# Reordered instruction streams on ScalarE, TensorE and VectorE in the raw-Bass GNN and FFN kernel: first-pair steps unrolled, last-pair steps rearranged, message and edge-validity steps moved in the node phase

A Trainium2 kernel in raw Bass, reviewed for correctness before it was run.

## The reference

~~~python
import numpy as np
import jax
import jax.numpy as jnp
def _softmax(x, axis=-1):
    return jax.nn.softmax(x, axis=axis)
def _gelu(x):
    return jax.nn.gelu(x, approximate=True)
def _silu(x):
    return jax.nn.silu(x)
def _sigmoid(x):
    return jax.nn.sigmoid(x)
def _layernorm(x, axis=-1, eps=1e-05):
    m = jnp.mean(x, axis=axis, keepdims=True)
    v = jnp.var(x, axis=axis, keepdims=True)
    return (x - m) / jnp.sqrt(v + eps)
def _scatter_add(tgt, idx, src, axis=0):
    return tgt.at[idx].add(src)
def _segment_sum(src, seg, n):
    return jax.ops.segment_sum(src, seg, n)
kernel_name = 'mk_gnn_ffn_d1_gnn_r8_e90bd3'
def setup_inputs(seed: int=0):
    np.random.seed(seed)
    _w = jnp.asarray
    def _rec_inputs():
        import jax
        import jax.numpy as jnp
        _gk = jax.random.key(seed)
        x = -8.776e-05 + 1 * jax.random.normal(jax.random.fold_in(_gk, 1), (1250, 512), jnp.float32)
        src = jax.random.randint(jax.random.fold_in(_gk, 2), (20000,), 0, 1250, jnp.int32)
        dst = jax.random.randint(jax.random.fold_in(_gk, 3), (20000,), 0, 1250, jnp.int32)
        _o = jnp.argsort(dst, stable=True)
        src = src[_o]
        dst = dst[_o]
        return (x, src, dst)
    x, src, dst = _rec_inputs()
    def _L0_gnn_setup():
        import jax, jax.numpy as jnp
        import numpy as np
        N_NODES = 1250
        N_EDGES = 20000
        DIM = 512
        LN_EPS = 1e-05
        key = jax.random.key(seed)
        ks = jax.random.split(key, 6)
        scale = 1.0 / np.sqrt(DIM)
        h = jax.random.normal(ks[0], (N_NODES, DIM), dtype=jnp.float32)
        edge_index = jax.random.randint(ks[1], (2, N_EDGES), 0, N_NODES, dtype=jnp.int32)
        W_self = jax.random.normal(ks[2], (DIM, DIM), dtype=jnp.float32) * scale
        b_self = jnp.zeros((DIM,), dtype=jnp.float32)
        W_neigh = jax.random.normal(ks[3], (DIM, DIM), dtype=jnp.float32) * scale
        b_neigh = jnp.zeros((DIM,), dtype=jnp.float32)
        ln_gamma = jnp.ones((DIM,), dtype=jnp.float32)
        ln_beta = jnp.zeros((DIM,), dtype=jnp.float32)
        return {'h': h, 'edge_index': edge_index, 'W_self': W_self, 'b_self': b_self, 'W_neigh': W_neigh, 'b_neigh': b_neigh, 'ln_gamma': ln_gamma, 'ln_beta': ln_beta}
    _L0_gnn_all = _L0_gnn_setup()
    _L0_gnn_in = {k: v for k, v in _L0_gnn_all.items() if k in ('W_self', 'b_self', 'W_neigh', 'b_neigh', 'ln_gamma', 'ln_beta')}
    del _L0_gnn_all
    def _L0_ffn_setup():
        import jax, jax.numpy as jnp
        import numpy as np
        E = 64
        K = 2
        CAP = 512
        H = 512
        FFN = 256
        B, S = (8, 512)
        key = jax.random.key(seed)
        ks = jax.random.split(key, 6)
        hidden_states = jax.random.normal(ks[0], (B, S, H), dtype=jnp.float32)
        router_w = jax.random.normal(ks[1], (E, H), dtype=jnp.float32) * (0.01 / np.sqrt(H))
        w1 = jax.random.normal(ks[2], (FFN, H), dtype=jnp.float32) * (1.0 / np.sqrt(H))
        b1 = jnp.zeros((FFN,), dtype=jnp.float32)
        w2 = jax.random.normal(ks[3], (H, FFN), dtype=jnp.float32) * (1.0 / np.sqrt(FFN))
        b2 = jnp.zeros((H,), dtype=jnp.float32)
        return {'hidden_states': hidden_states, 'router_w': router_w, 'w1': w1, 'b1': b1, 'w2': w2, 'b2': b2}
    _L0_ffn_all = _L0_ffn_setup()
    _L0_ffn_in = {k: v for k, v in _L0_ffn_all.items() if k in ('router_w', 'w1', 'b1', 'w2', 'b2')}
    del _L0_ffn_all
    return {'x': x, 'src': src, 'dst': dst, 'L0_gnn_W_self': _L0_gnn_in['W_self'], 'L0_gnn_b_self': _L0_gnn_in['b_self'], 'L0_gnn_W_neigh': _L0_gnn_in['W_neigh'], 'L0_gnn_b_neigh': _L0_gnn_in['b_neigh'], 'L0_gnn_ln_gamma': _L0_gnn_in['ln_gamma'], 'L0_gnn_ln_beta': _L0_gnn_in['ln_beta'], 'L0_ffn_router_w': _L0_ffn_in['router_w'], 'L0_ffn_w1': _L0_ffn_in['w1'], 'L0_ffn_b1': _L0_ffn_in['b1'], 'L0_ffn_w2': _L0_ffn_in['w2'], 'L0_ffn_b2': _L0_ffn_in['b2']}
def reference(x, src, dst, L0_gnn_W_self, L0_gnn_b_self, L0_gnn_W_neigh, L0_gnn_b_neigh, L0_gnn_ln_gamma, L0_gnn_ln_beta, L0_ffn_router_w, L0_ffn_w1, L0_ffn_b1, L0_ffn_w2, L0_ffn_b2):
    import jax
    import jax.numpy as jnp
    def _L0_gnn_ref(h, edge_index, W_self, b_self, W_neigh, b_neigh, ln_gamma, ln_beta):
        import jax, jax.numpy as jnp
        import numpy as np
        N_NODES = 1250
        N_EDGES = 20000
        DIM = 512
        LN_EPS = 1e-05
        n = h.shape[0]
        src = edge_index[0]
        dst = edge_index[1]
        msg = h[dst] @ W_neigh.T + b_neigh
        neigh = jax.ops.segment_sum(msg, src, num_segments=n)
        deg = jax.ops.segment_sum(jnp.ones(src.shape, h.dtype), src, num_segments=n)
        deg = jnp.maximum(deg, 1.0)
        neigh = neigh / deg[:, None]
        out = jax.nn.relu(h @ W_self.T + b_self + neigh)
        x = h + out
        mean = jnp.mean(x, axis=-1, keepdims=True)
        var = jnp.mean(jnp.square(x - mean), axis=-1, keepdims=True)
        return (x - mean) * jax.lax.rsqrt(var + LN_EPS) * ln_gamma + ln_beta
    def _L0_ffn_ref(hidden_states, router_w, w1, b1, w2, b2):
        import jax, jax.numpy as jnp
        import numpy as np
        E = 64
        K = 2
        CAP = 512
        H = 512
        FFN = 256
        B, S = (8, 512)
        orig_shape = hidden_states.shape
        x = hidden_states.reshape(-1, orig_shape[-1])
        T = x.shape[0]
        N = T * K
        logits = jnp.einsum('th,eh->te', x, router_w)
        probs_full = jax.nn.softmax(logits, axis=-1)
        probs, idx = jax.lax.top_k(probs_full, K)
        flat_e = idx.reshape(-1)
        flat_p = probs.reshape(-1)
        order = jnp.argsort(flat_e, stable=True)
        sorted_e = flat_e[order]
        counts = jnp.zeros((E,), jnp.int32).at[flat_e].add(1)
        offsets = jnp.concatenate([jnp.zeros((1,), jnp.int32), jnp.cumsum(counts)[:-1]])
        pos = jnp.arange(N, dtype=jnp.int32) - offsets[sorted_e]
        keep = pos < CAP
        slot = sorted_e * CAP + jnp.minimum(pos, CAP - 1)
        dest = jnp.where(keep, slot, E * CAP)
        tok = order // K
        buf = jnp.zeros((E * CAP + 1, x.shape[-1]), x.dtype).at[dest].set(x[tok])
        buf = buf[:-1]
        h = jax.nn.gelu(jnp.einsum('nh,fh->nf', buf, w1) + b1, approximate=False)
        y = jnp.einsum('nf,hf->nh', h, w2) + b2
        gate = jnp.where(keep, flat_p[order], 0.0)
        contrib = y[jnp.minimum(slot, E * CAP - 1)] * gate[:, None]
        out = jnp.zeros_like(x).at[tok].add(contrib)
        return out.reshape(orig_shape)
    edge_index = jnp.stack([src, dst])
    x = x + _L0_gnn_ref(_layernorm(x, axis=-1), edge_index, L0_gnn_W_self, L0_gnn_b_self, L0_gnn_W_neigh, L0_gnn_b_neigh, L0_gnn_ln_gamma, L0_gnn_ln_beta)
    x = x + _L0_ffn_ref(_layernorm(x, axis=-1)[None], L0_ffn_router_w, L0_ffn_w1, L0_ffn_b1, L0_ffn_w2, L0_ffn_b2)[0]
    return x
_drawn_inputs = setup_inputs
def setup_inputs(seed=0):
    import zlib
    import numpy as np
    out = dict(_drawn_inputs(seed))
    spreads = {'L0_gnn_b_self': (0.0, 0.1),
     'L0_gnn_b_neigh': (0.0, 0.1),
     'L0_gnn_ln_gamma': (1.0, 0.2),
     'L0_gnn_ln_beta': (0.0, 0.1),
     'L0_ffn_b1': (0.0, 0.8),
     'L0_ffn_b2': (0.0, 2.0)}
    factors = {'L0_ffn_router_w': 8.0, 'L0_ffn_w1': 5.804, 'L0_ffn_w2': 5.23}
    for name, (base, spread) in spreads.items():
        noise = np.random.default_rng([zlib.crc32(name.encode()), seed]).standard_normal(out[name].shape)
        drawn = base * np.exp(spread * noise) if base else spread * noise
        out[name] = jnp.asarray(drawn.astype(out[name].dtype))
    for name, factor in factors.items():
        out[name] = (out[name] * factor).astype(out[name].dtype)
    return out
~~~

## The kernel before

This version passed the check below.

Parts that the change does not touch are left out, as marked.

~~~python
import numpy as np
import concourse.bass as bass
from concourse import mybir
from contextlib import ExitStack
N_NODES, N_EDGES, DIM, FFN, EXPERTS, CAPACITY = 1250, 20000, 512, 256, 64, 512
LN_EPS = 1e-5
ROWS = 125
TILES = N_NODES // ROWS
PAIRS = TILES // 2
KC = DIM // 128
FC = FFN // 128
GROUP = 12
PARTS = 10
PART = N_NODES // PARTS
HOT_ROWS = GROUP * PARTS
PER_TILE = -(-ROWS // GROUP)
GROUPS = TILES * PER_TILE
DUOS = GROUPS // 2
QUADS = -(-GROUPS // 4)
QUAD_COLS = 4 * PART
HOT_SLOTS = 6
STAGE_SLOTS = 4
BEFORE = [0, 0, 1, 2, 1, 2, 1, 2, 2, 1]
AFTER = [0, 2, 2, 2, 2, 2, 2, 2, 2, 0]
HIDDEN_STEPS = [slice(0, 2 * ROWS)] * (PAIRS - 1) + [slice(0, ROWS), slice(ROWS, 2 * ROWS)]
BIAS_ROWS = 24
ALIGN = 8
WINDOW = 256
WCHUNKS = WINDOW // 128
STARTS = N_EDGES // ALIGN - WINDOW // ALIGN + 1
SAMPLES = N_EDGES // ALIGN // ROWS
ECHUNKS = N_EDGES // ROWS
ROUND = 1.5 * 2 ** 23
SRC_PARTS = [(0, 500), (500, 500), (1000, 250)]
SH, SW, SG, SF = 64.0, 256.0, 64.0, 16.0
def gnn_ffn(nc, x, windows, src, dst, w_neigh_t, w_self_t, biases, gamma, beta,
            router_t, w1_t, b1, w2_t, counts, out):
    f32, f16, i32, u32 = mybir.dt.float32, mybir.dt.float16, mybir.dt.int32, mybir.dt.uint32
    ALU, ACT, AX = mybir.AluOpType, mybir.ActivationFunctionType, mybir.AxisListType
    counts_dram = counts[:, :]
    rows_dram = counts[:, :].rearrange("g (d n) -> (g d) n", d=GROUP)
    def quad_groups(m):
        return range(4 * m, min(4 * m + 4, GROUPS))
    with ExitStack() as ctx:
        def sb(name, shape, dt=f32):
            return ctx.enter_context(nc.sbuf_tensor(name, shape, dt))
        def bank(name):
            return ctx.enter_context(nc.psum_tensor(name, [128, 512], f32))
        def sem(name):
            return ctx.enter_context(nc.semaphore(name))
# ... lines 51 to 187 left out
        xn_done, inv_deg_done, centred_done = sem("xn_done"), sem("inv_deg_done"), sem("centred_done")
        xT_made, xT_hi_done, xT_lo_done = sem("xT_made"), sem("xT_hi_done"), sem("xT_lo_done")
        logits_made, logits_read, shifted_done, exp_done = (sem("logits_made"), sem("logits_read"),
                                                           sem("shifted_done"), sem("exp_done"))
        probs_done, best_done, chosen_p_done = sem("probs_done"), sem("best_done"), sem("chosen_p_done")
# ... lines 193 to 203 left out
        def _(sp):
# ... lines 205 to 228 left out
            for m in range(QUADS):
                groups = quad_groups(m)
                sp.wait_ge(counts_staged, m + 1)
                sp.dma_start(counts_dram[groups.start:groups.stop].rearrange("g (p n) -> p g n", p=HOT_ROWS),
                             count_stage[:, m % STAGE_SLOTS, 0:PART * len(groups)].rearrange("p (g n) -> p g n", g=len(groups)))\
                    .then_inc(counts_written[m % STAGE_SLOTS], 16)
                while tile < TILES and (4 * m >= PER_TILE * (tile + 1) or m == QUADS - 1):
                    for n in range(PER_TILE * tile // 4, (PER_TILE * (tile + 1) - 1) // 4 + 1):
                        sp.wait_ge(counts_written[n % STAGE_SLOTS], 16 * (n // STAGE_SLOTS + 1))
# ... lines 238 to 298 left out
        def _(act):
# ... lines 300 to 324 left out
                cols = PART * len(quad_groups(m))
                act.wait_ge(counts_made, m + 1)
                if m >= STAGE_SLOTS:
                    act.wait_ge(counts_written[m % STAGE_SLOTS], 16 * (m // STAGE_SLOTS))
                act.activation(count_stage[:, m % STAGE_SLOTS, 0:cols], p_A[m % 2][0:HOT_ROWS, 0:cols], ACT.Copy)\
                    .then_inc(counts_staged, 1)
            m = 0
            for t in range(TILES):
                act.wait_ge(g_made, t + 1)
                act.activation(g_hi[:, t, :], p_G[0:ROWS, :], ACT.Copy, scale=SG / (SH * SW)).then_inc(g_hi_done, 1)
                for _ in range(BEFORE[t]):
                    stage_counts(m)
                    m += 1
                if t + 1 < TILES:
                    turned_high_h(t + 1)
                act.wait_ge(s_made, t + 1)
                act.activation(s_all[:, t, :], p_S[0:ROWS, :], ACT.Copy, scale=1.0 / (SH * SW)).then_inc(s_done, 1)
                for _ in range(AFTER[t]):
                    stage_counts(m)
                    m += 1
                if t == 1:
                    act.wait_ge(w1_in, 32)
                    split_hi(w1_raw[:], w1_hi[:])
                if t == 2:
                    act.wait_ge(wr_in, 16)
                    split_hi(wr_raw[:], wr_hi[:])
                if t == 3:
                    act.wait_ge(w2_in, 16)
                    split_hi(w2_raw[:], w2_hi[:])
            def turned_high(i):
                act.wait_ge(xT_made, i + 1)
                if i >= 2:
                    act.wait_ge(hid_made, i // 2)
                act.activation(xT_hi[:, :, i % 2, :], p_T[:, 0:KC * ROWS].rearrange("p (k n) -> p k n", k=KC),
                               ACT.Copy, scale=SH).then_inc(xT_hi_done, 1)
            def sum_squares(i, mean_sem, of, neg_mean, square, to, done):
                act.wait_ge(mean_sem, i + 1)
                act.activation(square[:, i % 2, :], of, ACT.Square, bias=neg_mean[:, i % 2, :],
                               accum_out=to[:, i % 2, :]).then_inc(done, 1)
            def squares_1(i):
                sum_squares(i, mean1_done, x1[:, i % 2, :], neg_mean1, square1, squares1, squares1_done)
            def squares_2(i):
                sum_squares(i, mean2_done, x_all[:, i, :], neg_mean2, square2, squares2, squares2_done)
            def exponentials(j):
                act.wait_ge(shifted_done, j + 1)
                act.activation(expd[:, :, :], shifted[:, :, :], ACT.Exp).then_inc(exp_done, 1)
            def gelus(n):
                tok = HIDDEN_STEPS[n]
                act.wait_ge(hid_made, n + 1)
                if n >= 1:
                    act.wait_ge(hid_done, n)
                for f in range(FC):
                    ins = act.activation(hid[:, f, tok], p_H[n][:, 2 * ROWS * f + tok.start:2 * ROWS * f + tok.stop],
                                         ACT.Gelu, bias=b1_col[:, f:f + 1], scale=1.0 / (SH * SW))
                ins.then_inc(gelu_done, 1)
            squares_1(0)
            squares_2(0)
            squares_1(1)
            turned_high(0)
            squares_2(1)
            squares_1(2)
            for j in range(PAIRS - 1):
                b = 2 * j
                if j >= 2:
                    turned_high(b)
                squares_2(b + 2)
                turned_high(b + 1)
                squares_1(b + 3)
                exponentials(j)
                if b + 4 < TILES:
                    squares_2(b + 3)
                    if j == 0:
                        turned_high(b + 2)
                        gelus(j)
                    squares_1(b + 4)
                if j >= 1:
                    gelus(j)
            squares_2(TILES - 1)
            turned_high(TILES - 2)
            turned_high(TILES - 1)
            exponentials(PAIRS - 1)
            gelus(PAIRS - 1)
            gelus(PAIRS)
        @block.tensor
        def _(pe):
            def products(bank_ap, pairs_, n_chunks, made, bias_pair=None):
                for k in range(n_chunks):
                    for m, (a, b) in enumerate(pairs_):
                        ins = pe.matmul(bank_ap, a(k), b(k), start=(k == 0 and m == 0),
                                        stop=(k == n_chunks - 1 and m == len(pairs_) - 1 and bias_pair is None))
                if bias_pair is not None:
                    ins = pe.matmul(bank_ap, *bias_pair, start=False, stop=True)
                if made is not None:
                    ins.then_inc(made, 1)
            def turn_h(t):
                pe.wait_ge(h_done, t + 1)
                if t >= 1:
                    pe.wait_ge(hT_lo_done, t)
                for k in range(KC):
                    ins = pe.transpose(p_T[:, ROWS * k:ROWS * (k + 1)], h_all[:, t, 128 * k:128 * (k + 1)],
                                       ident[0:ROWS, 0:ROWS])
                ins.then_inc(hT_made, 1)
            def h_times(t, w_hi, w_lo, n, bank_, made, first_lo=None):
                to = bank_[0:ROWS, :]
                for k in range(KC):
                    if first_lo is not None:
                        pe.wait_ge(w_lo_done, first_lo + k + 1)
                    pe.matmul(to, hT_hi[:, t % 2, k, :], w_hi[:, k, :], start=(k == 0), stop=False)
                    pe.matmul(to, hT_hi[:, t % 2, k, :], w_lo[:, k, :], start=False, stop=False)
                    pe.matmul(to, hT_lo[:, t % 2, k, :], w_hi[:, k, :], start=False, stop=False)
                if first_lo == 0:
                    pe.wait_ge(bias_scales_done, 2)
# ... lines 437 to 479 left out
                ins.then_inc(deg_made, 1)
            pe.wait_ge(const_done, 4)
            for k in range(SAMPLES):
                pe.wait_ge(below_done, 1 + k // (SAMPLES // 2))
                ins = pe.matmul(p_R[0:GROUPS, 0:1], below[:, :, k], ones[:, 0:1], start=(k == 0), stop=(k == SAMPLES - 1))
            ins.then_inc(start_counted, 1)
            turn_h(0)
            m = 0
            for t in range(TILES):
                if t >= 4:
                    part_degrees(t - 4)
                pe.wait_ge(hT_lo_done, t + 1)
                if t >= 1:
                    pe.wait_ge(g_lo_done, t)
                h_times(t, wn_hi, wn_lo, 0, p_G, g_made, 0 if t == 0 else None)
                for _ in range(BEFORE[t]):
                    count(m)
                    m += 1
                if t == 0:
                    pe.wait_ge(win_f_done, 1)
                    for n in range(2 * WCHUNKS):
                        kind, c = divmod(n, WCHUNKS)
                        ins = pe.transpose(p_R[:, GROUPS * n:GROUPS * (n + 1)], win[:, kind, 128 * c:128 * (c + 1)],
                                           ident[0:GROUPS, 0:GROUPS])
                    ins.then_inc(edges_turned, 1)
                if t + 1 < TILES:
                    turn_h(t + 1)
                if t >= 1:
                    pe.wait_ge(s_done, t)
                h_times(t, ws_hi, ws_lo, 1, p_S, s_made, KC if t == 0 else None)
                for _ in range(AFTER[t]):
                    count(m)
                    m += 1
                if t == 1:
                    pe.wait_ge(n_valid_done, 1)
                    pe.matmul(p_P[0:1, 0:1], n_valid[:, :], onesf[:, :], start=True, stop=True).then_inc(missed_counted, 1)
            for b in range(TILES - 4, TILES - 1):
                part_degrees(b)
            pe.wait_ge(w_lo_done, 2 * KC + 3)
            pe.wait_ge(bias_scales_done, 2)
            pe.wait_ge(const_done, 10)
            pe.wait_ge(missed_done, 1)
            n_missed = pe.value_load(missed[0:1, 0:1], min_val=0, max_val=N_EDGES)
            with pe.If(n_missed > 0):
                general_counts()
            def neighbours(i):
                src_tile = slice(ROWS * i, ROWS * (i + 1))
                if i == 0:
                    pe.wait_ge(g_lo_done, TILES)
                if i == 1:
                    pe.wait_ge(s_done, TILES)
                if i >= 2:
                    pe.wait_ge(neigh_read, i - 1)
                for b in range(TILES):
                    if i == 0 and b == TILES - 1:
                        pe.wait_ge(counts_in[b], 16)
                    pe.matmul(p_N[i % 2][0:ROWS, :], adj[:, b, src_tile], g_hi[:, b, :], start=(b == 0), stop=False)
                    ins = pe.matmul(p_N[i % 2][0:ROWS, :], adj[:, b, src_tile], g_lo[:, b, :], start=False,
                                    stop=(b == TILES - 1))
                ins.then_inc(neigh_made, 1)
            def turn_xn(i):
                pe.wait_ge(xn_done, i + 1)
                if i >= 1:
                    pe.wait_ge(xT_lo_done, i)
                for k in range(KC):
                    ins = pe.transpose(p_T[:, ROWS * k:ROWS * (k + 1)], xn[:, i % 2, 128 * k:128 * (k + 1)],
                                       ident[0:ROWS, 0:ROWS])
                ins.then_inc(xT_made, 1)
            def route(j):
                pe.wait_ge(xT_lo_done, 2 * j + 2)
                if j >= 1:
                    pe.wait_ge(logits_read, j)
                for u in range(2):
                    products(p_R[0:ROWS, EXPERTS * u:EXPERTS * (u + 1)],
                             [(lambda k: xT_hi[:, k, u, :], lambda k: wr_hi[:, k, :]),
                              (lambda k: xT_hi[:, k, u, :], lambda k: wr_lo[:, k, :]),
                              (lambda k: xT_lo[:, k, u, :], lambda k: wr_hi[:, k, :])], KC,
                             logits_made if u == 1 else None)
            def hidden(n):
                tok = HIDDEN_STEPS[n]
                used = slice(tok.start // ROWS, tok.stop // ROWS)
                if n == PAIRS:
                    pe.wait_ge(neigh_read, TILES - 1)
                elif n >= 1:
                    pe.wait_ge(gelu_done, n)
                for f in range(FC):
                    cols = slice(128 * f, 128 * (f + 1))
                    products(p_H[n][:, 2 * ROWS * f + tok.start:2 * ROWS * f + tok.stop],
                             [(lambda k: w1_hi[:, k, cols], lambda k: xT_hi[:, k, used, :]),
                              (lambda k: w1_hi[:, k, cols], lambda k: xT_lo[:, k, used, :]),
                              (lambda k: w1_lo[:, k, cols], lambda k: xT_hi[:, k, used, :])], KC,
                             hid_made if f == FC - 1 else None)
            def positions(j):
                pe.wait_ge(chosen_done, j + 1)
                if j >= 1:
                    pe.wait_ge(sum_done, j)
                    pe.wait_ge(gate_done, j)
                for u in range(2):
                    to = p_P[0:ROWS, EXPERTS * u:EXPERTS * (u + 1)]
                    pe.matmul(to, ones[:, :], chosen_sum[:, :], start=True, stop=False)
                    if u == 1:
                        pe.matmul(to, ones[:, :], chosen[:, 0, :], start=False, stop=False)
                    ins = pe.matmul(to, earlier[:, :], chosen[:, u, :], start=False, stop=True)
                ins.then_inc(pos_made, 1)
            def ffn_out(i):
                u = i % 2
                pe.wait_ge(hid_done, i // 2 + 1 if i < TILES - 1 else PAIRS + 1)
                if i == 1:
                    pe.wait_ge(deg_read, 1)
                if i >= 2:
                    pe.wait_ge(out_done, i - 1)
                tok = slice(ROWS * u, ROWS * (u + 1))
                products(p_Y[u][0:ROWS, :], [(lambda k: hid_hi[:, k, tok], lambda k: w2_hi[:, k, :]),
                                          (lambda k: hid_hi[:, k, tok], lambda k: w2_lo[:, k, :]),
                                          (lambda k: hid_lo[:, k, tok], lambda k: w2_hi[:, k, :])], FC, y_made,
                         (sf_rows[:, :], bias[:, 2, :]))
            neighbours(0)
            part_degrees(TILES - 1)
            neighbours(1)
            neighbours(2)
            for j in range(PAIRS - 1):
                b, c = 2 * j, 2 * (j - 1)
                turn_xn(b)
                neighbours(b + 3)
                turn_xn(b + 1)
                if j == 0:
                    neighbours(b + 4)
                else:
                    positions(j - 1)
                    ffn_out(c)
                route(j)
                if j > 0 and b + 4 < TILES:
                    neighbours(b + 4)
                hidden(j)
                if j >= 1:
                    ffn_out(c + 1)
            turn_xn(TILES - 2)
            ffn_out(TILES - 4)
            turn_xn(TILES - 1)
            positions(PAIRS - 2)
            ffn_out(TILES - 3)
            route(PAIRS - 1)
            hidden(PAIRS - 1)
            hidden(PAIRS)
            ffn_out(TILES - 2)
            positions(PAIRS - 1)
            ffn_out(TILES - 1)
        @block.vector
        def _(dve):
            steps = [0]
            def chain(ins):
                steps[0] += 1
                ins.then_inc(dve_step, 1)
                dve.wait_ge(dve_step, steps[0])
            def ts(o, i, s1, s2, op0, op1=None):
                return dve.tensor_scalar(o, i, s1, s2, op0) if op1 is None else dve.tensor_scalar(o, i, s1, s2, op0, op1)
            def stt(o, i0, s, i1, op0, op1):
                return dve.scalar_tensor_tensor(out=o, in0=i0, scalar=s, in1=i1, op0=op0, op1=op1)
            def statistics(src_ap, st, m, done):
                chain(dve.bn_stats(st, src_ap))
                dve.bn_aggr(m, st).then_inc(done, 1)
            def stats_x(t):
                dve.wait_ge(x_in[t], 16)
                if t >= 2:
                    dve.wait_ge(rstd_done, t - 1)
                    dve.wait_ge(h_done, t - 1)
                statistics(x_all[:, t, :], stats[:, t % 2, :], mv[:, t % 2, :], var_done)
            def norm_x(t):
                dve.wait_ge(var_done, t + 1)
                dve.wait_ge(rstd_done, t + 1)
                ts(h_all[:, t, :], x_all[:, t, :], mv[:, t % 2, 0:1], rstd[:, t % 2, :],
                   ALU.subtract, ALU.mult).then_inc(h_done, 1)
            def split_lo(raw, hi, lo, n):
                dve.wait_ge(w_hi_done, n + 1)
                stt(lo, raw, SW, hi, ALU.mult, ALU.subtract).then_inc(w_lo_done, 1)
            def turned_low_h(t):
                dve.wait_ge(hT_hi_done, t + 1)
                stt(hT_lo[:, t % 2, :, :].rearrange("p k n -> p (k n)"), p_T[:, 0:KC * ROWS], SH,
# ... lines 658 to 672 left out
            chain(ts(start_f[:, :], p_R[0:GROUPS, 0:1], -1.0, 0.0, ALU.add, ALU.max))
            ts(start_u[:, :], start_f[:, :], float(STARTS - 1), None, ALU.min).then_inc(start_done, 1)
            dve.wait_ge(bias_hi_done, 1)
            stt(bias_halves[:, 1, :], bias_raw[:, :], SW, bias_halves[:, 0, :], ALU.mult, ALU.subtract).then_inc(bias_done, 1)
            split_lo(wn_raw[:, 1, :], wn_hi[:, 1, :], wn_lo[:, 1, :], 1)
            turned_low_h(0)
            for k in range(2, KC):
                split_lo(wn_raw[:, k, :], wn_hi[:, k, :], wn_lo[:, k, :], k)
            stats_x(1)
            def edge_keys():
                dve.wait_ge(edges_turned, 1)
                dve.wait_ge(const_done, 6)
                s_, d_ = [p_R[:, WCHUNKS * GROUPS * kind:WCHUNKS * GROUPS * (kind + 1)].rearrange(
                    "p (c g) -> p g c", c=WCHUNKS) for kind in range(2)]
                chain(ts(tenth, s_, 1.0 / PART, 0.5 - 0.5 / PART, ALU.mult, ALU.subtract))
                stt(first_row, d_, float(PARTS), base_row[:, 0:GROUPS, :], ALU.mult, ALU.subtract)
                chain(ts(tenth, tenth, ROUND, ROUND, ALU.add, ALU.subtract))
                dve.tensor_tensor(key_col[:, 0, :, :], first_row, tenth, ALU.add).then_inc(key_cols_done, 1)
                stt(key_col[:, 1, :, :], tenth, -float(PART), s_, ALU.mult, ALU.add).then_inc(key_cols_done, 1)
                dve.wait_ge(key_cols_done, 2)
                dve.wait_ge(const_done, 7)
            def count_valid():
                ts(valid, first_row, 1.0, None, ALU.is_ge)
                d_ = p_R[:, WCHUNKS * GROUPS:2 * WCHUNKS * GROUPS].rearrange("p (c g) -> p g c", c=WCHUNKS)
                chain(stt(next_row, d_, float(PARTS), base_row[:, 1:GROUPS + 1, :], ALU.mult, ALU.subtract))
                dve.scalar_tensor_tensor(out=next_row, in0=next_row, scalar=1.0, in1=valid, op0=ALU.is_lt,
                                         op1=ALU.mult, accum_out=n_valid[:, :]).then_inc(n_valid_done, 1)
            def one_hots(duo):
                q = duo % HOT_SLOTS
                if duo >= HOT_SLOTS:
                    dve.wait_ge(counts_made, (duo - HOT_SLOTS) // 2 + 1)
                keys = key_col[:, :, 2 * duo:2 * duo + 2, :].rearrange("p k g c -> p k (g c)")
                for hot, n, first, kind in ((hot_row, HOT_ROWS, 1, 0), (hot_col, PART, 0, 1)):
                    ins = dve.tensor_tensor(hot[:, q, :, :], iota4[:, first:first + n, :],
                                            keys[:, kind:kind + 1, :].broadcast_to([128, n, 2 * WCHUNKS]), ALU.is_equal)
                ins.then_inc(hot_done, 1)
            def message_low(t):
                dve.wait_ge(g_hi_done, t + 1)
                stt(g_lo[:, t, :], p_G[0:ROWS, :], SG / (SH * SW), g_hi[:, t, :], ALU.mult, ALU.subtract).then_inc(g_lo_done, 1)
            split_lo(ws_raw[:, 0, :], ws_hi[:, 0, :], ws_lo[:, 0, :], KC)
            norm_x(1)
            for k in range(1, KC):
                split_lo(ws_raw[:, k, :], ws_hi[:, k, :], ws_lo[:, k, :], KC + k)
            edge_keys()
            turned_low_h(1)
            stats_x(2)
            message_low(0)
            one_hots(0)
            norm_x(2)
            for duo in range(1, 4):
                one_hots(duo)
            count_valid()
            stats_x(3)
            duo = 4
            for t in range(1, TILES):
                if t + 2 < TILES:
                    norm_x(t + 2)
                message_low(t)
                if t + 1 < TILES:
                    for n in range(min(2 * BEFORE[t + 1], DUOS - duo)):
                        one_hots(duo)
                        duo += 1
                        if n == 0:
                            turned_low_h(t + 1)
                    if BEFORE[t + 1] == 0:
                        turned_low_h(t + 1)
                if t + 3 < TILES:
                    stats_x(t + 3)
                if t == 1:
                    split_lo(w1_raw[:], w1_hi[:], w1_lo[:], 2 * KC)
                if t == 2:
                    split_lo(wr_raw[:], wr_hi[:], wr_lo[:], 2 * KC + 1)
                    dve.wait_ge(missed_counted, 1)
                    ts(missed[:, :], p_P[0:1, 0:1], -1.0, float(N_EDGES), ALU.mult, ALU.add).then_inc(missed_done, 1)
                if t == 3:
                    split_lo(w2_raw[:], w2_hi[:], w2_lo[:], 2 * KC + 2)
                if t + 1 < TILES:
                    for _ in range(2 * AFTER[t + 1]):
                        one_hots(duo)
                        duo += 1
            assert duo == DUOS
            dve.wait_ge(missed_done, 1)
            dve.wait_ge(s_done, TILES)
            dve.wait_ge(const_done, 10)
            dve.wait_ge(xb_done, TILES)
            def general_counts():
                for t in range(TILES):
                    dve.wait_ge(counts_in[t], 16)
                dve.wait_ge(src_in, 16)
                dve.wait_ge(w_lo_done, 2 * KC + 3)
                dve.tensor_copy(all_src, src_all[:, :]).then_inc(gen_ready, 1)
                ts(all_dst, dst_all[:, :], 1.0, None, ALU.add).then_inc(gen_ready, 1)
                dve.memset(all_deg, 0.0).then_inc(gen_ready, 1)
                dve.wait_ge(gen_ready, 3)
                with dve.Fori(0, ECHUNKS) as c:
                    ts(all_src_hot, iota[0:ROWS, 0:N_NODES], all_src[:, bass.ds(c, 1)], None, ALU.is_equal)\
                        .then_inc(gen_src_hot, 1)
                    dve.wait_ge(gen_deg_made, c + 1)
                    dve.tensor_tensor(all_deg, all_deg, p_R[0:ROWS, 0:TILES], ALU.add).then_inc(gen_deg_added, 1)
                    dve.wait_ge(gen_deg_added, c + 1)
                ts(all_deg, all_deg, 1.0, SG, ALU.max, ALU.mult).then_inc(gen_ready, 1)
                dve.wait_ge(gen_ready, 4)
                dve.reciprocal(all_inv_deg, all_deg).then_inc(gen_ready, 1)
                dve.wait_ge(gen_ready, 5)
                with dve.Fori(0, TILES) as b:
                    dve.memset(all_counts, 0.0).then_inc(gen_zeroed, 1)
# ... lines 779 to 810 left out
            with dve.If(n_missed > 0):
                dve.tensor_copy(inv_deg[:, :], all_inv_deg).then_inc(gen_ready, 1)
                dve.wait_ge(gen_ready, 6)
            def before_relu(i):
                u = i % 2
                dve.wait_ge(neigh_made, i + 1)
                stt(relu_in[:, u, :], p_N[u][0:ROWS, :], inv_deg[:, i:i + 1], s_all[:, i, :], ALU.mult, ALU.add).then_inc(neigh_read, 1)
            def residual(i):
                u = i % 2
                dve.wait_ge(neigh_read, i + 1)
                dve.scalar_tensor_tensor(out=x1[:, u, :], in0=relu_in[:, u, :], scalar=0.0, in1=h_all[:, i, :],
                                         op0=ALU.max, op1=ALU.add, accum_out=sum1[:, u, :]).then_inc(x1_done, 1)
            def mean_1(i):
                dve.wait_ge(x1_done, i + 1)
                ts(neg_mean1[:, i % 2, :], sum1[:, i % 2, :], -1.0 / DIM, None, ALU.mult).then_inc(mean1_done, 1)
            def centre(i):
                u = i % 2
                dve.wait_ge(mean1_done, i + 1)
                stt(centred[:, u, :], x1[:, u, :], neg_mean1[:, u, :], gam[:, :], ALU.add, ALU.mult).then_inc(centred_done, 1)
            def gnn_out(i):
                u = i % 2
                dve.wait_ge(centred_done, i + 1)
                dve.wait_ge(rstd1_done, i + 1)
                dve.scalar_tensor_tensor(out=x_all[:, i, :], in0=centred[:, u, :], scalar=rstd1[:, u, :],
                                         in1=x_all[:, i, :], op0=ALU.mult, op1=ALU.add,
                                         accum_out=sum2[:, u, :]).then_inc(x2_done, 1)
            def mean_2(i):
                dve.wait_ge(x2_done, i + 1)
                ts(neg_mean2[:, i % 2, :], sum2[:, i % 2, :], -1.0 / DIM, None, ALU.mult).then_inc(mean2_done, 1)
            def norm_2(i):
                u = i % 2
                dve.wait_ge(rstd2_done, i + 1)
                if i >= 2:
                    dve.wait_ge(xT_made, i - 1)
                ts(xn[:, u, :], x_all[:, i, :], neg_mean2[:, u, :], rstd2[:, u, :], ALU.add, ALU.mult).then_inc(xn_done, 1)
            def xT_low(i):
                dve.wait_ge(xT_hi_done, i + 1)
                stt(xT_lo[:, :, i % 2, :], p_T[:, 0:KC * ROWS].rearrange("p (k n) -> p k n", k=KC), SH,
                    xT_hi[:, :, i % 2, :], ALU.mult, ALU.subtract).then_inc(xT_lo_done, 1)
            def wide(ap):
                return ap.unsqueeze(2).broadcast_to([ROWS, 2, EXPERTS])
            def softmax_in(j):
                dve.wait_ge(logits_made, j + 1)
                ts(logits[:, :, :], p_R[0:ROWS, 0:2 * EXPERTS].rearrange("p (u e) -> p u e", u=2),
                   1.0 / (SH * SW), None, ALU.mult).then_inc(logits_read, 1)
                dve.wait_ge(logits_read, j + 1)
                chain(dve.tensor_reduce(top[:, :], logits[:, :, :], AX.X, ALU.max))
                dve.tensor_tensor(shifted[:, :, :], logits[:, :, :], wide(top[:, :]), ALU.subtract).then_inc(shifted_done, 1)
            def softmax_out(j):
                dve.wait_ge(exp_done, j + 1)
                chain(dve.tensor_reduce(esum[:, :], expd[:, :, :], AX.X, ALU.add))
                chain(dve.reciprocal(rsum[:, :], esum[:, :]))
                dve.tensor_tensor(probs[:, :, :], expd[:, :, :], wide(rsum[:, :]), ALU.mult).then_inc(probs_done, 1)
            def best_two(j):
                dve.wait_ge(probs_done, j + 1)
                dve.max(best[:, 0, :], probs[:, 0, :])
                chain(dve.max(best[:, 1, :], probs[:, 1, :]))
                dve.max_index(best_at[:, 0, :], best[:, 0, :], probs[:, 0, :])
                dve.max_index(best_at[:, 1, :], best[:, 1, :], probs[:, 1, :]).then_inc(best_done, 1)
            def choose(j):
                dve.wait_ge(best_done, j + 1)
                chain(dve.tensor_copy(best_f[:, :, :], best_at[:, :, :]))
# ... lines 873 to 879 left out
                ins.then_inc(chosen_done, 1)
            def chosen_probs(j):
                dve.wait_ge(chosen_done, j + 1)
                dve.tensor_tensor(chosen_p[:, :, :], probs[:, :, :], chosen[:, :, :], ALU.mult).then_inc(chosen_p_done, 1)
            def gates(j):
                dve.wait_ge(chosen_p_done, j + 1)
                dve.wait_ge(pos_made, j + 1)
# ... lines 887 to 890 left out
                if j < PAIRS - 1:
                    chain(dve.tensor_tensor(chosen_sum[:, :], chosen_sum[:, :], chosen[:, 0, :], ALU.add))
                    dve.tensor_tensor(chosen_sum[:, :], chosen_sum[:, :], chosen[:, 1, :], ALU.add).then_inc(sum_done, 1)
            def hidden_high(n):
                tok = HIDDEN_STEPS[n]
                dve.wait_ge(gelu_done, n + 1)
                if n >= 1:
                    dve.wait_ge(y_made, 2 * n if n < PAIRS - 1 else TILES - 3 + n - (PAIRS - 1))
                ts(hid_hi[:, :, tok], hid[:, :, tok], SF, None, ALU.mult).then_inc(hid_hi_done, 1)
            def hidden_low(n):
                tok = HIDDEN_STEPS[n]
                dve.wait_ge(hid_hi_done, n + 1)
                stt(hid_lo[:, :, tok], hid[:, :, tok], SF, hid_hi[:, :, tok], ALU.mult, ALU.subtract).then_inc(hid_done, 1)
            def result(i):
                u = i % 2
                dve.wait_ge(y_made, i + 1)
                dve.wait_ge(gate_done, i // 2 + 1)
                stt(s_all[:, i, :], p_Y[u][0:ROWS, :], gate_s[:, u, :], x_all[:, i, :], ALU.mult, ALU.add).then_inc(out_done, 1)
            before_relu(0)
            residual(0)
            mean_1(0)
            centre(0)
            gnn_out(0)
            mean_2(0)
            before_relu(1)
            residual(1)
            mean_1(1)
            norm_2(0)
            centre(1)
            gnn_out(1)
            mean_2(1)
            xT_low(0)
            before_relu(2)
            residual(2)
            mean_1(2)
            norm_2(1)
            centre(2)
            for j in range(PAIRS - 1):
                b, c, d = 2 * j, 2 * (j - 1), 2 * (j - 2)
                gnn_out(b + 2)
                if j >= 2:
                    xT_low(b)
                mean_2(b + 2)
                if j >= 2:
                    hidden_high(j - 1)
                    result(d + 1)
                    hidden_low(j - 1)
                norm_2(b + 2)
                before_relu(b + 3)
                xT_low(b + 1)
                residual(b + 3)
                if j >= 1:
                    gates(j - 1)
                mean_1(b + 3)
                if j >= 1:
                    result(c)
                centre(b + 3)
                softmax_in(j)
                gnn_out(b + 3)
                softmax_out(j)
                mean_2(b + 3)
                best_two(j)
                if b + 4 < TILES:
                    choose(j)
                    norm_2(b + 3)
                    chosen_probs(j)
                    if j == 0:
                        xT_low(b + 2)
                    before_relu(b + 4)
                    residual(b + 4)
                    mean_1(b + 4)
                    centre(b + 4)
                    if j == 0:
                        hidden_high(j)
                        hidden_low(j)
            hidden_high(PAIRS - 2)
            hidden_low(PAIRS - 2)
            choose(PAIRS - 2)
            xT_low(TILES - 2)
            norm_2(TILES - 1)
            chosen_probs(PAIRS - 2)
            result(TILES - 5)
            xT_low(TILES - 1)
            gates(PAIRS - 2)
            result(TILES - 4)
            softmax_in(PAIRS - 1)
            result(TILES - 3)
            softmax_out(PAIRS - 1)
            best_two(PAIRS - 1)
            hidden_high(PAIRS - 1)
            hidden_low(PAIRS - 1)
            choose(PAIRS - 1)
            chosen_probs(PAIRS - 1)
            hidden_high(PAIRS)
            hidden_low(PAIRS)
            gates(PAIRS - 1)
            result(TILES - 2)
            result(TILES - 1)
def kernel(**inputs):
    import concourse.bacc as _bacc
    from concourse.bass_utils import run_bass_kernel_spmd as _run
    src = np.ascontiguousarray(inputs["src"])
    dst = np.ascontiguousarray(inputs["dst"])
    span = WINDOW // ALIGN
    windows = np.concatenate([np.reshape(e, (N_EDGES // ALIGN, ALIGN))[k:k + STARTS]
                              for e in (src, dst) for k in range(span)], axis=1)
    arrays_in = [
        ("x", inputs["x"]), ("windows", windows), ("src", src), ("dst", dst),
        ("w_neigh_t", inputs["L0_gnn_W_neigh"].T), ("w_self_t", inputs["L0_gnn_W_self"].T),
        ("biases", np.concatenate([inputs["L0_gnn_b_neigh"], inputs["L0_gnn_b_self"], inputs["L0_ffn_b2"]])),
        ("gamma", inputs["L0_gnn_ln_gamma"]), ("beta", inputs["L0_gnn_ln_beta"]),
        ("router_t", inputs["L0_ffn_router_w"].T), ("w1_t", inputs["L0_ffn_w1"].T), ("b1", np.reshape(inputs["L0_ffn_b1"], (FC, 128)).T),
        ("w2_t", inputs["L0_ffn_w2"].T),
    ]
    nc = _bacc.Bacc("TRN2", target_bir_lowering=False, num_devices=1)
    arrays, args = {}, []
    for name, a in arrays_in:
        a = np.ascontiguousarray(a)
        arrays[f"in_{name}"] = a
        args.append(nc.dram_tensor(f"in_{name}", a.shape, mybir.dt.from_np(a.dtype), kind="ExternalInput").ap())
    args.append(nc.dram_tensor("counts", (GROUPS, GROUP * N_NODES), mybir.dt.float16, kind="Internal").ap())
    args.append(nc.dram_tensor("result", (N_NODES, DIM), mybir.dt.float32, kind="ExternalOutput").ap())
    gnn_ffn(nc, *args)
    r = _run(nc, [arrays], core_ids=[0])
    return r.results[0]["result"]
~~~

## The change

The change shortens stalls by reordering work inside each engine's in-order queue while keeping every computation the same. The first pair of tiles is unrolled so that `turned_high(3)` and `xT_low(3)` run early. The last full pair runs `hidden(3)` ahead of `route(3)`, so GELU can start before the softmax. In the node phase `message_low` and `turned_low_h` move forward, and the validity count with its one-element matmul moves back one tile. Two waits are added where program order no longer implies the ordering: `logits_made` in `turned_high` and `xT_lo_done` in `hidden`.

~~~diff
--- before.py
+++ after.py
@@ -354,8 +354,9 @@
             def turned_high(i):
                 act.wait_ge(xT_made, i + 1)
                 if i >= 2:
                     act.wait_ge(hid_made, i // 2)
+                    act.wait_ge(logits_made, i // 2)
                 act.activation(xT_hi[:, :, i % 2, :], p_T[:, 0:KC * ROWS].rearrange("p (k n) -> p k n", k=KC),
                                ACT.Copy, scale=SH).then_inc(xT_hi_done, 1)
             def sum_squares(i, mean_sem, of, neg_mean, square, to, done):
                 act.wait_ge(mean_sem, i + 1)
@@ -382,25 +383,33 @@
             squares_1(1)
             turned_high(0)
             squares_2(1)
             squares_1(2)
-            for j in range(PAIRS - 1):
+            squares_2(2)
+            turned_high(1)
+            squares_1(3)
+            exponentials(0)
+            squares_2(3)
+            turned_high(2)
+            gelus(0)
+            turned_high(3)
+            squares_1(4)
+            squares_2(4)
+            for j in range(1, PAIRS - 1):
                 b = 2 * j
                 if j >= 2:
                     turned_high(b)
-                squares_2(b + 2)
-                turned_high(b + 1)
+                    squares_2(b + 2)
+                    turned_high(b + 1)
                 squares_1(b + 3)
-                exponentials(j)
                 if b + 4 < TILES:
+                    exponentials(j)
                     squares_2(b + 3)
-                    if j == 0:
-                        turned_high(b + 2)
-                        gelus(j)
                     squares_1(b + 4)
-                if j >= 1:
                     gelus(j)
             squares_2(TILES - 1)
+            gelus(PAIRS - 2)
+            exponentials(PAIRS - 2)
             turned_high(TILES - 2)
             turned_high(TILES - 1)
             exponentials(PAIRS - 1)
             gelus(PAIRS - 1)
@@ -509,9 +518,9 @@
                 h_times(t, ws_hi, ws_lo, 1, p_S, s_made, KC if t == 0 else None)
                 for _ in range(AFTER[t]):
                     count(m)
                     m += 1
-                if t == 1:
+                if t == 2:
                     pe.wait_ge(n_valid_done, 1)
                     pe.matmul(p_P[0:1, 0:1], n_valid[:, :], onesf[:, :], start=True, stop=True).then_inc(missed_counted, 1)
             for b in range(TILES - 4, TILES - 1):
                 part_degrees(b)
@@ -557,8 +566,9 @@
                              logits_made if u == 1 else None)
             def hidden(n):
                 tok = HIDDEN_STEPS[n]
                 used = slice(tok.start // ROWS, tok.stop // ROWS)
+                pe.wait_ge(xT_lo_done, min(2 * n + 2, TILES))
                 if n == PAIRS:
                     pe.wait_ge(neigh_read, TILES - 1)
                 elif n >= 1:
                     pe.wait_ge(gelu_done, n)
@@ -596,29 +606,34 @@
             neighbours(0)
             part_degrees(TILES - 1)
             neighbours(1)
             neighbours(2)
-            for j in range(PAIRS - 1):
+            turn_xn(0)
+            neighbours(3)
+            turn_xn(1)
+            neighbours(4)
+            route(0)
+            hidden(0)
+            for j in range(1, PAIRS - 1):
                 b, c = 2 * j, 2 * (j - 1)
                 turn_xn(b)
                 neighbours(b + 3)
                 turn_xn(b + 1)
-                if j == 0:
+                positions(j - 1)
+                ffn_out(c)
+                if b + 4 < TILES:
+                    route(j)
                     neighbours(b + 4)
+                    hidden(j)
                 else:
-                    positions(j - 1)
-                    ffn_out(c)
-                route(j)
-                if j > 0 and b + 4 < TILES:
-                    neighbours(b + 4)
-                hidden(j)
-                if j >= 1:
-                    ffn_out(c + 1)
+                    hidden(j)
+                    route(j)
+                ffn_out(c + 1)
             turn_xn(TILES - 2)
             ffn_out(TILES - 4)
             turn_xn(TILES - 1)
+            ffn_out(TILES - 3)
             positions(PAIRS - 2)
-            ffn_out(TILES - 3)
             route(PAIRS - 1)
             hidden(PAIRS - 1)
             hidden(PAIRS)
             ffn_out(TILES - 2)
@@ -712,28 +727,31 @@
             split_lo(ws_raw[:, 0, :], ws_hi[:, 0, :], ws_lo[:, 0, :], KC)
             norm_x(1)
             for k in range(1, KC):
                 split_lo(ws_raw[:, k, :], ws_hi[:, k, :], ws_lo[:, k, :], KC + k)
+            message_low(0)
+            turned_low_h(1)
             edge_keys()
-            turned_low_h(1)
             stats_x(2)
-            message_low(0)
             one_hots(0)
             norm_x(2)
             for duo in range(1, 4):
                 one_hots(duo)
-            count_valid()
             stats_x(3)
             duo = 4
             for t in range(1, TILES):
+                message_low(t)
+                if t == 1:
+                    turned_low_h(t + 1)
                 if t + 2 < TILES:
                     norm_x(t + 2)
-                message_low(t)
+                if t == 1:
+                    count_valid()
                 if t + 1 < TILES:
                     for n in range(min(2 * BEFORE[t + 1], DUOS - duo)):
                         one_hots(duo)
                         duo += 1
-                        if n == 0:
+                        if n == 0 and t > 1:
                             turned_low_h(t + 1)
                     if BEFORE[t + 1] == 0:
                         turned_low_h(t + 1)
                 if t + 3 < TILES:
@@ -741,8 +759,9 @@
                 if t == 1:
                     split_lo(w1_raw[:], w1_hi[:], w1_lo[:], 2 * KC)
                 if t == 2:
                     split_lo(wr_raw[:], wr_hi[:], wr_lo[:], 2 * KC + 1)
+                if t == 3:
                     dve.wait_ge(missed_counted, 1)
                     ts(missed[:, :], p_P[0:1, 0:1], -1.0, float(N_EDGES), ALU.mult, ALU.add).then_inc(missed_done, 1)
                 if t == 3:
                     split_lo(w2_raw[:], w2_hi[:], w2_lo[:], 2 * KC + 2)
@@ -924,9 +943,33 @@
             residual(2)
             mean_1(2)
             norm_2(1)
             centre(2)
-            for j in range(PAIRS - 1):
+            gnn_out(2)
+            mean_2(2)
+            norm_2(2)
+            before_relu(3)
+            xT_low(1)
+            residual(3)
+            mean_1(3)
+            centre(3)
+            softmax_in(0)
+            gnn_out(3)
+            softmax_out(0)
+            mean_2(3)
+            best_two(0)
+            choose(0)
+            norm_2(3)
+            chosen_probs(0)
+            xT_low(2)
+            before_relu(4)
+            hidden_high(0)
+            residual(4)
+            hidden_low(0)
+            mean_1(4)
+            centre(4)
+            xT_low(3)
+            for j in range(1, PAIRS - 1):
                 b, c, d = 2 * j, 2 * (j - 1), 2 * (j - 2)
                 gnn_out(b + 2)
                 if j >= 2:
                     xT_low(b)
@@ -936,42 +979,41 @@
                     result(d + 1)
                     hidden_low(j - 1)
                 norm_2(b + 2)
                 before_relu(b + 3)
-                xT_low(b + 1)
+                if j >= 2:
+                    xT_low(b + 1)
                 residual(b + 3)
-                if j >= 1:
-                    gates(j - 1)
+                gates(j - 1)
                 mean_1(b + 3)
-                if j >= 1:
-                    result(c)
+                result(c)
                 centre(b + 3)
-                softmax_in(j)
-                gnn_out(b + 3)
-                softmax_out(j)
-                mean_2(b + 3)
-                best_two(j)
                 if b + 4 < TILES:
+                    softmax_in(j)
+                    gnn_out(b + 3)
+                    softmax_out(j)
+                    mean_2(b + 3)
+                    best_two(j)
                     choose(j)
                     norm_2(b + 3)
                     chosen_probs(j)
-                    if j == 0:
-                        xT_low(b + 2)
                     before_relu(b + 4)
                     residual(b + 4)
                     mean_1(b + 4)
                     centre(b + 4)
-                    if j == 0:
-                        hidden_high(j)
-                        hidden_low(j)
+            gnn_out(TILES - 1)
+            mean_2(TILES - 1)
             hidden_high(PAIRS - 2)
             hidden_low(PAIRS - 2)
+            softmax_in(PAIRS - 2)
+            norm_2(TILES - 1)
+            softmax_out(PAIRS - 2)
+            result(TILES - 5)
+            best_two(PAIRS - 2)
+            xT_low(TILES - 2)
             choose(PAIRS - 2)
-            xT_low(TILES - 2)
-            norm_2(TILES - 1)
+            xT_low(TILES - 1)
             chosen_probs(PAIRS - 2)
-            result(TILES - 5)
-            xT_low(TILES - 1)
             gates(PAIRS - 2)
             result(TILES - 4)
             softmax_in(PAIRS - 1)
             result(TILES - 3)
~~~

## The check

The check is the build for the chip, then a run in the instruction-level simulator with its race detector on. The run must end, and the outputs must be finite and agree with the reference within bounds. The ways it can end:

A. it passes
B. a data race: two accesses to the same memory (SBUF, PSUM or DRAM) that nothing orders, a PSUM bank conflict among them
C. a semaphore race: a wait that different increments can meet, or an increment or clear that is not ordered with a wait and can change what the wait sees
D. deadlock or hang: instructions wait on each other for ever, whether the build finds the cycle, the simulator stops, or the run times out
E. NaN or inf turns up in an output or on the way
F. wrong values: finite, but they differ from the reference by more than the check allows
G. a read of memory that was never written or still holds another tile's data, or an access out of bounds
H. the build refuses the kernel: no space, an operand or instruction that the hardware rules do not allow, or a check of the builder such as low-precision accumulation
I. the chip stops the program with an error

## The review, before the run

**xT_hi and xT_lo reuse (highest risk).** `turned_high(i)` overwrites slot `i % 2`, which `route` and `hidden` of the previous pair read.
- The old code waited only on `hid_made`, because `route(j)` always preceded `hidden(j)` on TensorE. At j=3 the order is now `hidden(3)`, `route(3)`.
- The added `act.wait_ge(logits_made, i // 2)` gives `turned_high(8)` both `hid_made >= 4` and `logits_made >= 4`.
- `xT_low(i)` waits for `xT_hi_done`, so xT_lo inherits the same ordering.
- `hidden(3)` no longer has `route(3)` before it. Its new wait is `min(2*3+2, 10)` = 8, so tiles 6 and 7 are complete. For n=4 and n=5 the value is 10.

**Deadlock, first pair.**
- `xT_low(2)` needs `turned_high(2)`, which needs `turn_xn(2)`, `hidden(0)` and `route(0)`. These need only `xT_lo_done >= 2` and `norm_2(2)`, both earlier on VectorE.
- `xT_low(3)` needs `turn_xn(3)`. That needs `neighbours(5)` (`neigh_read >= 4`, from `before_relu(3)`), `norm_2(3)` and `xT_low(2)`, all earlier.
- `squares_1(4)` now follows `turned_high(3)`, and `gnn_out(4)` follows `xT_low(3)`. There is no cycle.

**Deadlock, last pairs.**
- `hidden_high(3)` needs `gelus(3)` and `y_made >= 6`. `ffn_out(5)` needs `out_done >= 4`, given by `result(3)`.
- `softmax_out(3)` needs `exponentials(3)`, now after `gelus(3)`. `gelus(3)` needs `hid_done >= 3` and `hid_made >= 4`, both already met.
- `ffn_out(6)` needs `hid_done >= 4` and `out_done >= 5`. `ffn_out(7)`, now ahead of `positions(3)`, needs `out_done >= 6`, and `result(5)` precedes `gates(3)` on VectorE.
- `hidden_high(4)` and `hidden_high(5)` need `y_made` 7 and 8, which `ffn_out(6)` and `ffn_out(7)` supply.

**Call counts.** Each of `turned_high`, `xT_low`, `norm_2`, `neighbours`, `ffn_out` and `result` runs once for 0..9 in ascending order. The softmax, choice, gate and position steps run once for 0..4, and `hidden` and `gelus` once for 0..5. `squares_1` and `squares_2` keep their interleaving, so the order offered to the unseen rstd producer is the same.

**Two-slot buffers.** `mean_2(9)` still follows `norm_2(7)`, and `residual(i)` still follows `gnn_out(i-2)`. `softmax_in(3)` follows `softmax_out(2)`, so `shifted` and `expd` are free. `choose(3)` follows `gates(2)`, which waited for `pos_made >= 3`. `gates(3)` follows `result(5)`, so `gate_s` is free.

**PSUM.** `hidden(3)` waits for `gelu_done >= 3`, `route` for `logits_read`, `ffn_out` for `out_done`, and `turn_xn` for `xT_lo_done`. No open accumulation group interleaves with another in the visible code.

**Node phase.**
- `message_low(0)` needs `g_hi_done >= 1`. The old `turned_low_h(1)` already depended on that ScalarE step, and nothing `edge_keys` produces feeds it.
- `turned_low_h(2)` runs exactly once, at t=1: the `t > 1` guard suppresses the old call and `BEFORE[2]` is 1.
- `hT_lo` slot 0 is free by then. `turned_high_h(2)` follows `g_hi(1)`, hence `g_made >= 2`, hence the S(0) matmuls.
- `message_low(t)` ahead of `norm_x(t+2)` is safe, because G(t) needs `norm_x(t)` and `turned_low_h(t)`, both earlier, and not `norm_x(t+2)`.

**Validity count.** `count_valid` runs in VectorE trip 1. TensorE waits for `n_valid_done` at the end of t=2, and VectorE reads `p_P` in trip 3. Counts 3 and 4 before that matmul use duos 6 to 9, produced in VectorE trip 1. `p_R` is not rewritten meanwhile.

**Least trusted place.** `first_row`, `valid` and `next_row` look like views whose storage is not shown, and `first_row` now lives longer. New work beside `count_valid` includes `g_lo[:, 1]`, `g_hi[:, 2]`, `h_all[:, 3]` and hT slot 0. The first three look like 125-partition tensors, while this scratch spans 128 partitions. `count(2)` needs duos 4 and 5, made after `count_valid`, so no `adj` tile can load earlier. An overlap is unlikely.

**Numerics and build.** No operand, shape, dtype or scale changes.

Chances: A 88%, B 5%, C 1%, D 3%, E 0.5%, F 1%, G 0.5%, H 0.5%, I 0.5%.

Forecast: A

## The result

The version passed the check.

## An earlier try

An earlier version of this change failed with a data race:

~~~text
RaceCondition: Single-core race (core 0)
WRITE(xT) without proper synchronization with prior op READ(xT) which is PE instruction #1074, but this WRITE is only synchronized with PE instructions through #1059.
Prior Instruction I-2123 :  PE Matmult out=[dt.float32@p_A0_set:[[512, 128], [1, 250]]] in=[dt.float16@xT_set:[[2000, 128], [1, 250]], dt.float16@w1_lo_set:[[1024, 128], [1, 128]]] start_tensor_calc=False stop_tensor_calc=False tile_size=(128, 128) tile_position=(0, 0) 
Current Instruction I-621 : ACT Activation wait:S[hid_made]>=3 out=[dt.float16@xT_set+125:[[2000, 128], [250, 4], [1, 125]]] in=[dt.float32@p_T_set:[[512, 128], [1, 500]], 0, 64, 0] func=ActivationFunctionType.Copy  update:S[xT_hi_done]++1
~~~

From that version to this one:

~~~diff
--- before.py
+++ after.py
@@ -349,18 +349,19 @@
                     act.wait_ge(wr_in, 16)
                     split_hi(wr_raw[:], wr_hi[:])
                 if t == 3:
                     act.wait_ge(w2_in, 16)
                     split_hi(w2_raw[:], w2_hi[:])
             def turned_high(i):
                 act.wait_ge(xT_made, i + 1)
                 if i >= 2:
                     act.wait_ge(hid_made, i // 2)
+                    act.wait_ge(logits_made, i // 2)
                 act.activation(xT_hi[:, :, i % 2, :], p_T[:, 0:KC * ROWS].rearrange("p (k n) -> p k n", k=KC),
                                ACT.Copy, scale=SH).then_inc(xT_hi_done, 1)
             def sum_squares(i, mean_sem, of, neg_mean, square, to, done):
                 act.wait_ge(mean_sem, i + 1)
                 act.activation(square[:, i % 2, :], of, ACT.Square, bias=neg_mean[:, i % 2, :],
                                accum_out=to[:, i % 2, :]).then_inc(done, 1)
             def squares_1(i):
                 sum_squares(i, mean1_done, x1[:, i % 2, :], neg_mean1, square1, squares1, squares1_done)
             def squares_2(i):
@@ -560,18 +561,19 @@
                 for u in range(2):
                     products(p_R[0:ROWS, EXPERTS * u:EXPERTS * (u + 1)],
                              [(lambda k: xT_hi[:, k, u, :], lambda k: wr_hi[:, k, :]),
                               (lambda k: xT_hi[:, k, u, :], lambda k: wr_lo[:, k, :]),
                               (lambda k: xT_lo[:, k, u, :], lambda k: wr_hi[:, k, :])], KC,
                              logits_made if u == 1 else None)
             def hidden(n):
                 tok = HIDDEN_STEPS[n]
                 used = slice(tok.start // ROWS, tok.stop // ROWS)
+                pe.wait_ge(xT_lo_done, min(2 * n + 2, TILES))
                 if n == PAIRS:
                     pe.wait_ge(neigh_read, TILES - 1)
                 elif n >= 1:
                     pe.wait_ge(gelu_done, n)
                 for f in range(FC):
                     cols = slice(128 * f, 128 * (f + 1))
                     products(p_H[n][:, 2 * ROWS * f + tok.start:2 * ROWS * f + tok.stop],
                              [(lambda k: w1_hi[:, k, cols], lambda k: xT_hi[:, k, used, :]),
                               (lambda k: w1_hi[:, k, cols], lambda k: xT_lo[:, k, used, :]),
~~~

## Which parts matter

Each of these was run through the same check:

- the change without its part at lines 358 to 386 (from `act.activation(xT_hi[:, :, i % 2, :], p_T[:, 0:KC * ROWS].rearrange("p`) of the kernel before: deadlocked ("DeadlockException: Deadlock detected! / simulate(): machine quiescent with 64 timeline(s) still parked — deadlock: /   core 0 I-1751: parked on DeviceAcquire { device: Engine { engine: PE, component: WAIT_STAGE }, role: OTHER, parts: DeviceParts { mask: 65535, mode: 0 } }")
- the change without its part at lines 390 to 561 (from `squares_2(b + 2)`) of the kernel before: failed with a data race ("RaceCondition: Single-core race (core 0) / WRITE(ws_hi) without proper synchronization with prior op WRITE(ws_hi) which is Activation instruction #91, but this WRITE is only synchronized with Activation instructions through #90. / Prior Instruction I-583 : ACT Activation wait:S[mean2_done]>=5 out=[dt.float32@ws_hi_set:[[1024, 125], [1, 512]], dt.float32@squares2_set:[[2, 125], [1, 1]]] in=[dt.float32@x_all_set+2048:[[5120, 125], [1, 512]], dt.float32@neg_mean2_set:[[2, 125], [1, 1]], 1, 0] func=ActivationFunctionType.Square  update:S[squares2_done]++1")
- the change without its part at lines 600 to 620 (from `for j in range(PAIRS - 1):`) of the kernel before: passed the check

## Why

**xT slots at the last full pair.** The earlier try decides this. It had the same order but lacked both added waits, and it raced.

The racing write lands at `xT_set+125`, which is slot 1, and waits `S[hid_made]>=3`. The write is therefore `turned_high(7)`, since 7 // 2 = 3 and 7 is odd.

The printed gap fits the TensorE order at j=3. If #1059 is the last transpose of `turn_xn(7)`, then `positions(2)` takes 5 matmuls and `ffn_out(4)` takes 7. Instruction #1074 is then the third matmul of `hidden(3)`. That matmul is `w1_lo` against `xT_hi` at k=0, and the message prints exactly those operands at offset 0.

So `hidden(3)`, now ahead of `route(3)`, had lost `route`'s wait for `xT_lo_done` and read slot 1 with nothing ordering it against `turned_high(7)`. In this version `pe.wait_ge(xT_lo_done, min(2 * n + 2, TILES))` asks for 8 at n=3. The eighth increment comes from `xT_low(7)`, which itself waits for `xT_hi_done >= 8`, so both halves are written. A value of 7 would leave tile 7 open. Without the `min`, n=5 would ask for 12 of only 10 increments and hang. Neither was run.

**The `logits_made` wait.** It cannot have cured that race, because `logits_made >= 3` comes from `route(2)`, before `hidden(3)`. For `turned_high(8)` the wait on `xT_made >= 9` already follows `route(3)`: `turn_xn(8)` stands after it on TensorE, and the detector's "through #1059" covers a prefix of the engine's order. The wait looks redundant. A version without it alone was not run.

**Unrolled first pair and shortened loop body on ScalarE.** The two must change together.
- *Without the unroll.* The shortened body skips `squares_2(2)` and `turned_high(1)`, and later `turned_high(2)`, `squares_2(4)` and `turned_high(3)`.
  - ScalarE reaches `squares_1(3)`; the next `turned_high` stands after it, at j=2.
  - VectorE has `norm_2(2)`, then `xT_low(1)`, then `mean_1(3)`.
  - `squares_1(3)` waits for `mean_1(3)`, and `xT_low(1)` waits for a second `xT_hi_done`, so neither moves. VectorE may stop earlier, at `norm_2(2)`; the rstd producer is left out.
  - TensorE then stops at `route(0)`, which agrees with the parked PE in the message.
- *Without the body change.* `squares_2(4)` runs twice in a row.
  - The raced write waits `S[mean2_done]>=5` and reads `x_all_set+2048`, which is tile 4 at 512 per tile.
  - A repeat waits for a count already met, so nothing orders it behind the first. It is ordered only through `squares_1(4)`, by way of `rstd1_done` and `gnn_out(4)`, which fits #91 against #90. The second writer is not named in the printed text.
  - This run also left out the `hidden` wait and the validity matmul's move to t=2, but the race reported is this one.

**TensorE order.** Leaving out the rearranged loop and tail passed. The new ScalarE and VectorE orders therefore also work with the old TensorE order. The first-pair unroll there repeats the old order; the real moves are `hidden(3)` before `route(3)` and `ffn_out(7)` before `positions(3)`.

**Validity count.** Before its one-element matmul at t=2, TensorE runs counts 3 and 4, which use duos 6 to 9. VectorE makes those at the end of trip 1. VectorE waits for `missed_counted` only in trip 3, so the order holds. A wait in trip 1 ahead of those duos would be a cycle (not run).

**Not settled.** No run isolates the node-phase moves or either added wait alone. The storage behind `first_row` and `valid` is in omitted lines; only the two passing runs that contain these moves (the whole change, and the change without its TensorE order) vouch for it.

## On a chip

The Trainium skill's page "VectorE: DVE Perf Modes" warns that on trn2 high-rate semaphore increments from one engine can deadlock another, and advises spacing them in kernels with dense on-completion increments from several engines. This kernel attaches increments to most steps on several engines, and nothing shown tests that on hardware. Whether the new order is actually faster is also not shown.

## The review in hindsight

The forecast was right. The deciding step was in the first section: "`hidden(3)` no longer has `route(3)` before it. Its new wait is `min(2*3+2, 10)` = 8, so tiles 6 and 7 are complete." That is the wait whose absence fits the earlier try's race, and the review ranked the place as the highest risk.

There is one omission. The review credited `logits_made` with ordering `turned_high(8)` after `route(3)`, and explained the old code by `hid_made` alone. It did not check the first wait in the same function, `act.wait_ge(xT_made, i + 1)`. `turn_xn(8)` stands after `route(3)` and `hidden(3)` on TensorE, so that wait already gives the order. This did not affect the verdict.

The call-count check ("runs once for 0..9 in ascending order") was sound. The left-out runs show what breaks it: missing calls, `squares_2(2)` and `turned_high(1)` the first of them, hang, and a repeated `squares_2(4)` fits the reported race.

## What to carry to other kernels

When a step moves ahead of another on the same engine, list the waits it used to inherit from the step it passed and state again those that its operands need. In the earlier try `hidden(3)` passed `route(3)`, lost its `xT_lo_done` wait, and raced. When a loop's first trip is unrolled, count every call over the unrolled part and the loop together: missing calls hung here, and a doubled one fits the race reported, on one engine's own output. Work out with numbers which of two added waits closes a race.
